# A change to a kernel

A Trainium2 kernel in raw Bass. Each change is traced through the code before it is run; then its result is given, and at the end why.

## The inputs

From the reference program:

~~~python
kernel_name = 'mk_conv_seq_d2_conv_nhwc512_r2_5fb94e'
~~~

The reference program's inputs, by name, type and shape:

~~~text
x: float32 [4, 32, 32, 256]
L0_conv_ln_g: float32 [256]
L0_conv_ln_b: float32 [256]
L0_conv_wq: float32 [256, 256]
L0_conv_bq: float32 [256]
L0_conv_wv: float32 [256, 256]
L0_conv_bv: float32 [256]
L0_conv_dw_w: float32 [256, 1, 7, 7]
L0_conv_dw_b: float32 [256]
L0_conv_pw_w: float32 [2, 256, 1, 1]
L0_conv_mq_w: float32 [256, 256]
L0_conv_mq_b: float32 [256]
L0_conv_mk_w: float32 [256, 256]
L0_conv_mk_b: float32 [256]
L0_conv_mv_w: float32 [256, 256]
L0_conv_mv_b: float32 [256]
L0_conv_mo_w: float32 [256, 256]
L0_conv_mo_b: float32 [256]
L0_conv_mlp_w: float32 [256, 256]
L0_conv_mlp_b: float32 [256]
L1_conv_w_theta: float32 [256, 32]
L1_conv_b_theta: float32 [32]
L1_conv_w_phi: float32 [256, 32]
L1_conv_b_phi: float32 [32]
L1_conv_w_g: float32 [256, 128]
L1_conv_b_g: float32 [128]
L1_conv_w_o: float32 [128, 256]
L1_conv_b_o: float32 [256]
L1_conv_sigma: float32 []
~~~

## The kernel

This version passes the check below. Parts that the changes do not touch are left out, as marked.

~~~python
from contextlib import ExitStack
import numpy as np
import concourse.bass as bass
from concourse import mybir
F32 = mybir.dt.float32
F32R = mybir.dt.float32r
I32 = mybir.dt.int32
ALU = mybir.AluOpType
ACT = mybir.ActivationFunctionType
AX = mybir.AxisListType
P = 128
B, H, W, C = 4, 32, 32, 256
HW = H * W
NT = HW // P
# ... lines 15 to 22 left out
NJ = HW // C
# ... lines 24 to 26 left out
UNITS = NHG * NJ
# ... lines 28 to 75 left out
FRONT_SLOTS = {"qimg0": 0, "qimg1": 1, "conv0": 2, "qh0": 4, "conv1": 3, "off": 4, "kh": 6, "qh1": 7}
FRONT_SLOTS_OF_1 = {"conv0": 1, "conv1": 2, "off": 3, "qh0": 4, "kh": 6, "qh1": 7}
FIRST_STEPS, LAST_STEPS = range(6), range(6, TAPS * TAPS)
def in_front(b, s, stage):
    slots_of = FRONT_SLOTS_OF_1 if b == 0 else FRONT_SLOTS
    return b + 1 < B and slots_of.get(stage) == s
def dense_order():
    order = [("qimg", 0, cb, jp) for cb in range(CB) for jp in range(2)]
    order += [("qh", 0, 0, hg) for hg in range(NHG)] + [("conv", 0, cb) for cb in range(CB)]
    order += [("qh", 0, 1, 0), ("off", 0), ("qh", 0, 1, 1)] + [("qimg", 1, 0, jp) for jp in range(2)]
    order += [("kh", 0)] + [("qimg", 1, 1, jp) for jp in range(2)]
    for b, s in slots():
# ... lines 88 to 93 left out
        if in_front(b, s, "off"):
            order += [("off", n)]
        if s == 0:
            order += [("den", mm)] * fin + [("o", mm, cb, jp) for cb in range(2) for jp in range(2)] * fin
            order += [("qimg", n, 0, jp) for jp in range(2)] * in_front(b, s, "qimg0")
# ... lines 99 to 107 left out
        if in_front(b, s, "conv0"):
            order += [("conv", n, 0)]
        if in_front(b, s, "conv1") and s == 2:
# ... lines 111 to 113 left out
        if in_front(b, s, "qh1"):
# ... lines 115 to 117 left out
        if in_front(b, s, "conv1") and s == 3:
            order += [("conv", n, 1)]
        if in_front(b, s, "qimg1"):
# ... lines 121 to 125 left out
        if in_front(b, s, "qh0"):
# ... lines 127 to 131 left out
        if in_front(b, s, "kh"):
# ... lines 133 to 163 left out
def build(nc, a, out):
# ... lines 165 to 168 left out
    with ctx:
# ... lines 170 to 204 left out
        xa = sb("xa", [P, NT, C])
        xln = sb("xln", [P, NT, C])
# ... lines 207 to 221 left out
        st1 = sb("st1", [P, NT, 6])
        mv1 = sb("mv1", [P, NT, 2])
        rs1 = sb("rs1", [P, NT])
# ... lines 225 to 232 left out
        z_all = sb("z_all", [P, 2, 2, NJ, C])
        z = [z_all[:, k] for k in range(2)]
        zn = sb("zn", [P, NJ, C])
        st2 = st1
        mv2 = sb("mv2", [P, NT, 2])
        rs2 = sb("rs2", [P, NT])
# ... lines 239 to 245 left out
        rd1 = sb("rd1", [P, NT])
# ... lines 247 to 287 left out
        ln1_stat = signal("ln1_stat", NT)
        ln1_aggr = signal("ln1_aggr", NT)
        ln1_log = signal("ln1_log", 1)
        ln1_dev = signal("ln1_dev", 1)
        ln1_scaled = signal("ln1_scaled", NT)
        xln_ready = signal("xln_ready", NT)
# ... lines 294 to 309 left out
        ln2_stat = signal("ln2_stat", NT)
        ln2_aggr = signal("ln2_aggr", NT)
        ln2_log = signal("ln2_log", 2)
        ln2_dev = signal("ln2_dev", 2)
        zn_done = signal("zn_done", NT)
# ... lines 315 to 380 left out
        def norm_tile(b, cb):
            return xa[:, 0:NJ] if b == B - 1 and cb else zn[:]
# ... lines 383 to 390 left out
        def by_rows_of(ps):
            return ps.rearrange("p a s -> p (a s)").rearrange("p (q j) -> p j q", j=NJ)
# ... lines 393 to 397 left out
        def _(sp):
            def load_a(b):
                if b:
                    sp.wait_ge(xln_ready.sem, xln_ready.at(b - 1, NT))
                rows = x_rows[b].rearrange("(t p) c -> p t c", p=P)
                for half in range(2):
                    sp.dma_start(xa[:, half * NJ:(half + 1) * NJ], rows[:, half * NJ:(half + 1) * NJ]
                                 ).then_inc(xa_in[half].sem, 16)
            def load_z(b):
# ... lines 407 to 414 left out
                sp.dma_start(z[b % 2], x_rows[b].rearrange("(k p j) c -> p k j c", k=2, j=NJ)).then_inc(z_in.sem, 16)
# ... lines 416 to 449 left out
            def store(b):
                rows = out_rows[b].rearrange("(k p j) c -> p k j c", k=2, j=NJ)
# ... lines 452 to 456 left out
            def slot(b, s):
                n, mm = b + 1, b - 2
                cur, front, fin = b < B, n < B, 0 <= mm < B
                if in_front(b, s, "qimg1"):
# ... lines 461 to 471 left out
                if in_front(b, s, "conv0") and b:
# ... lines 473 to 475 left out
                if in_front(b, s, "kh"):
# ... lines 477 to 497 left out
        def _(pe):
# ... lines 499 to 546 left out
            def q_image(b, cb):
                for jp in range(2):
                    ps = open_bank(dense, "qimg", b, cb, jp)
                    if cb == 0:
                        pe.wait_ge(xln_ready.sem, xln_ready.at(b, (jp + 1) * NJ))
# ... lines 552 to 570 left out
            def offsets(b):
                ps = open_bank(dense, "off", b)
                pe.wait_ge(conv_done.sem, conv_done.at(b, 1))
                read_by(dense, "conv", b, 1)
                for st in range(2):
                    for kt in range(CB):
                        ins = pe.matmul(ps[:, 0, 2 * st:2 * st + 2], gel[:, kt, st * P:(st + 1) * P], pw_c[:, kt:4:2],
                                        start=kt == 0, stop=kt == 1)
                close_bank(ins, dense, "off", b)
            def queries(b, half, groups=range(NHG)):
                for hg in groups:
                    ps = open_bank(dense, "qh", b, half, hg)
                    for kt in range(2):
                        ins = pe.matmul(ps[:].rearrange("p a s -> p (a s)"), w_qh[:, kt, hg * P:(hg + 1) * P],
                                        xln_tile(b)[:, kt:NT:2, half * P:(half + 1) * P], start=kt == 0, stop=kt == 1)
# ... lines 586 to 655 left out
            def turn_rows(b, cb):
                for kt in range(CB):
                    ps = open_bank(dense, "znt", b, cb, kt)
                    if kt == 0:
                        pe.wait_ge(zn_done.sem, zn_done.at(b, (cb + 1) * NJ))
                    for j in range(NJ):
# ... lines 662 to 666 left out
                    ps = open_bank(dense, "mlp", b, cb, jp)
                    if jp == 0:
                        read_by(dense, "znt", b, cb, 0)
                        read_by(dense, "znt", b, cb, 1)
                    for jj in range(2):
                        j = 2 * jp + jj
                        for kt in range(CB):
                            pe.matmul(ps[:, jj, :], turned_tile(b)[:, kt, cb * HALF + j * P:cb * HALF + (j + 1) * P],
                                      mlp[:, kt, :], start=kt == 0, stop=False)
                        ins = pe.matmul(ps[:, jj, :], ones_r[:], mlpb_hl[:], start=False, stop=True)
                    close_bank(ins, dense, "mlp", b, cb, jp)
            def turn_output(b, cb):
                for kt in range(CB):
                    ps = open_bank(dense, "yt", b, cb, kt)
                    if kt == 0:
                        pe.wait_ge(y_done.sem, y_done.at(b, 2 * cb + 2))
                    for j in range(NJ):
                        ins = pe.transpose(ps[:, j // 2, (j % 2) * P:(j % 2 + 1) * P],
                                           z[b % 2][:, cb, j, kt * P:(kt + 1) * P], ident)
                    close_bank(ins, dense, "yt", b, cb, kt)
            def project1(b, name, w, lh):
                ps = open_bank(dense, name, b, lh)
                for kt in range(CB):
                    read_by(dense, "yt", b, lh, kt)
                    ins = pe.matmul(ps[:].rearrange("p a s -> p (a s)"), w[:, kt, :],
                                    turned_tile(b)[:, kt, lh * HALF:(lh + 1) * HALF], start=kt == 0, stop=kt == 1)
                close_bank(ins, dense, name, b, lh)
            def scores1(b, lh):
                if lh == 0:
                    pe.wait_ge(ph_step.sem, ph_step.at(b, 4))
                    pe.wait_ge(th_lo.sem, th_lo.at(b, 2))
                open_bank(s_ring, "s1", b, lh)
                for n in range(4):
                    ins = pe.matmul(ps_s[:, n, :], th_st[0:96, n * S_ + lh * P:n * S_ + (lh + 1) * P],
                                    ph_st[0:96, :], start=True, stop=True)
                close_bank(ins, s_ring, "s1", b, lh)
            def max_rows1(b):
                ps = open_bank(dense, "mxt1", b)
                for lh in range(2):
                    read_by(s_ring, "s1", b, lh)
                    ins = pe.transpose(ps[0:4, 0, lh * P:(lh + 1) * P], mx1[:, lh, :], ident)
                close_bank(ins, dense, "mxt1", b)
            def shifted1(b, lh):
                if lh == 0:
                    pe.wait_ge(max1_in.sem, max1_in.at(b, 2))
                open_bank(t_ring, "t1", b, lh)
                for mt in range(2):
                    ins = pe.matmul(ps_t[:, 2 * mt:2 * mt + 2, :].rearrange("p a s -> p (a s)"),
                                    ph_st[0:98, mt * P:(mt + 1) * P], th_st[0:98, lh * HALF:(lh + 1) * HALF],
                                    start=True, stop=True)
                close_bank(ins, t_ring, "t1", b, lh)
            def project_g(b):
                ps = open_bank(dense, "gwo", b)
                pe.wait_ge(g_bias.sem, g_bias.at(b, 1))
                for mt in range(2):
                    ins = pe.matmul(ps[:, mt, :], g_pool[:, mt * P:(mt + 1) * P], w_o[:], start=True, stop=True)
                close_bank(ins, dense, "gwo", b)
            def sums1(b):
                ps = open_bank(dense, "den", b)
                for lh in range(2):
                    read_by(t_ring, "t1", b, lh)
                for mt in range(2):
                    for q in range(4):
                        rows = turned_tile(b)[:, mt].rearrange("p (cb j q r) -> p q cb j r", cb=2, q=4, j=NJ)[:, q]
                        ins = pe.matmul(ps[32 * q:32 * q + 32, 0, :], ones[:], rows, start=mt == 0, stop=mt == 1)
                close_bank(ins, dense, "den", b)
            def mix1(b, cb):
                for jp in range(2):
                    ps = open_bank(dense, "o", b, cb, jp)
                    if cb == 0 and jp == 0:
                        read_by(dense, "gwo", b)
                    for jj in range(2):
                        j = 2 * jp + jj
                        for mt in range(2):
                            ins = pe.matmul(ps[:, jj, :],
                                            turned_tile(b)[:, mt, cb * HALF + j * P:cb * HALF + (j + 1) * P],
                                            gwo[:, mt, :], start=mt == 0, stop=mt == 1)
                    close_bank(ins, dense, "o", b, cb, jp)
            def slot(b, s):
                n, m, mm = b + 1, b - 1, b - 2
# ... lines 747 to 752 stand in the diff
                    scores(b, s, 0)
                if unit_of(b, s, 2):
# ... lines 755 to 761 stand in the diff
                    mix1(mm, 0)
                    mix1(mm, 1)
                if s == 0 and cur:
                    scores(b, s, 0)
                if s == 0 and b == 0:
                    value_rows(b)
                if in_front(b, s, "qimg0"):
                    q_image(n, 0)
                if s == 0 and post:
                    turn_rows(m, 0)
                if s == 1 and post:
                    mlp_rows(m, 0)
                if s == 2 and cur and b:
                    value_rows(b)
                if s == 3 and post:
                    project(m, 1, 0)
                    project(m, 1, 1)
                    project1(m, "tp", w_tp, 0)
                if s == 4 and post:
                    turn_rows(m, 1)
                if in_front(b, s, "conv0"):
                    conv(n, 0, FIRST_STEPS if b == 0 else range(TAPS * TAPS))
                if in_front(b, s, "conv1") and b == 0:
                    conv(n, 1, FIRST_STEPS)
                if s == 6 and post:
                    project1(m, "tp", w_tp, 1)
                    project1(m, "g", w_g, 1)
                if s == 7 and post:
                    max_rows1(m)
                    project_g(m)
                if cur:
                    scores(b, s, 1)
                if unit_of(b, s, 2):
                    shifted(*unit_of(b, s, 2), 1)
                if in_front(b, s, "conv0") and b == 0:
                    conv(n, 0, LAST_STEPS)
                if in_front(b, s, "conv1"):
                    conv(n, 1, LAST_STEPS if b == 0 else range(TAPS * TAPS))
                if in_front(b, s, "qimg1"):
                    q_image(n, 1)
                if s == 2 and post:
                    turn_output(m, 0)
                if s == 3 and post:
                    project1(m, "g", w_g, 0)
                if in_front(b, s, "qh0"):
                    queries(n, 0)
                if s == 4 and post:
                    mlp_rows(m, 1)
                if s == 5 and post:
                    turn_output(m, 1)
                if s == 6 and post:
                    scores1(m, 0)
                if in_front(b, s, "kh"):
                    keys(n)
                if s == 6 and post:
                    scores1(m, 1)
                if s == 7:
                    if b == 0:
                        for_rest.wait(pe)
                    for lh in range(2):
                        project(b, 0, lh)
                        if post:
                            shifted1(m, lh)
            for_q.wait(pe)
            turn_weights(wq, ps_s[:, 0:2, :])
            setup_queries()
            q_image(0, 0)
            setup_vectors()
            q_image(0, 1)
            setup_bias()
            pe.wait_ge(setup_act, A_QUERY)
            queries(0, 0)
            pe.wait_ge(setup_pool, P_CONV)
            conv(0, 0)
            pe.wait_ge(setup_pool, P_CONV + 1)
            conv(0, 1)
            queries(0, 1, [0])
            offsets(0)
            queries(0, 1, [1])
            setup_values()
# ... lines 842 to 891 left out
        def _(act):
# ... lines 893 to 901 left out
            def row_deviation(b):
                with_exp()
                act.wait_ge(ln1_aggr.sem, ln1_aggr.at(b, NT))
# ... lines 905 to 907 left out
            def residual_deviation(b, cb):
                with_exp()
                rows = slice(cb * NJ, (cb + 1) * NJ)
                act.wait_ge(ln2_aggr.sem, ln2_aggr.at(b, (cb + 1) * NJ))
# ... lines 912 to 924 left out
            def offset_tanh(b):
                with_gelu()
                ps = await_bank(act, dense, "off", b)
                drain(act.activation(pos[:], ps[:, 0, 0:4], ACT.Tanh), dense, "off", b)
# ... lines 929 to 977 left out
            def output_turned(b, cb):
                for kt in range(CB):
                    ps = await_bank(act, dense, "yt", b, cb, kt)
                    drain(act.activation(
                        turned_tile(b)[:, kt, cb * HALF:(cb + 1) * HALF].rearrange("p (q j) -> p q j", j=NJ),
                        ps[:].rearrange("p a (c q) -> p q (a c)", c=2), ACT.Copy), dense, "yt", b, cb, kt)
            def theta_hi(b, lh):
                ps = await_bank(act, dense, "tp", b, lh)
                act.activation(th_st[0:3 * C8, lh * HALF:(lh + 1) * HALF].rearrange("p (j q) -> p j q", j=NJ),
# ... lines 987 to 997 left out
            def slot(b, s):
# ... lines 999 to 1002 left out
                if in_front(b, s, "off"):
                    offset_tanh(n)
                if in_front(b, s, "qh1"):
# ... lines 1006 to 1029 left out
                if in_front(b, s, "qh0"):
                    query_hi(n, 0)
                if in_front(b, s, "conv1"):
# ... lines 1033 to 1038 left out
                if in_front(b, s, "kh"):
# ... lines 1040 to 1110 left out
        def _(dve):
# ... lines 1112 to 1143 left out
            def row_stats(b, tiles=range(NT)):
                for t in tiles:
                    if t % NJ == 0:
                        dve.wait_ge(xa_in[t // NJ].sem, xa_in[t // NJ].at(b, 1))
                    dve.bn_stats(st1[:, t, :], xa[:, t, :]).then_inc(ln1_stat.sem, 1)
                if NT - 1 not in tiles:
                    return
                dve.wait_ge(ln1_stat.sem, ln1_stat.at(b, NT))
                for t in range(NT):
                    dve.bn_aggr(mv1[:, t, :], st1[:, t, :]).then_inc(ln1_aggr.sem, 1)
            def row_scale(b, tiles):
                if 0 in tiles:
                    dve.wait_ge(ln1_aggr.sem, ln1_aggr.at(b, NT))
# ... lines 1157 to 1159 left out
            def row_shift(b, tiles):
                dve.wait_ge(ln1_dev.sem, ln1_dev.at(b, 1))
                if b >= 2 and 0 in tiles:
                    for hg in range(NHG):
                        await_bank(dve, dense, "qh", 0 if b == 2 else b - 1, 1, hg)
                for t in tiles:
                    dve.wait_ge(ln1_scaled.sem, ln1_scaled.at(b, t + 1))
                    dve.scalar_tensor_tensor(xln_tile(b)[:, t, :], xa[:, t, :], rs1[:, t:t + 1], lnb_all[:],
                                             ALU.mult, ALU.add).then_inc(xln_ready.sem, 1)
            def row_norm(b, tiles):
                row_scale(b, tiles)
                row_shift(b, tiles)
# ... lines 1172 to 1197 left out
            def positions(b):
                k = dense.use("off", b)
                dve.wait_ge(k.drained, k.done)
                dve.scalar_tensor_tensor(pos[:], pos[:], POS_SCALE, refs, ALU.mult, ALU.add).then_inc(pos_step.sem, 1)
                dve.wait_ge(pos_step.sem, pos_step.at(b, 1))
                dve.tensor_scalar(base[:], pos[:], -0.5, 0.0, ALU.add, ALU.max).then_inc(pos_step.sem, 1)
                dve.wait_ge(pos_step.sem, pos_step.at(b, 2))
                dve.tensor_scalar(base[:], base[:], float(W - 2), ROUND, ALU.min, ALU.add).then_inc(pos_step.sem, 1)
                dve.wait_ge(pos_step.sem, pos_step.at(b, 3))
                dve.tensor_scalar(base[:], base[:], ROUND, None, ALU.subtract).then_inc(pos_step.sem, 1)
                dve.wait_ge(pos_step.sem, pos_step.at(b, 4))
                dve.scalar_tensor_tensor(rows[:], base[:, 0:4:2], float(W), base[:, 1:4:2], ALU.mult,
                                         ALU.add).then_inc(pos_step.sem, 1)
                dve.wait_ge(pos_step.sem, pos_step.at(b, 5))
                for below in range(2):
                    dve.tensor_scalar(row_of[:, below, :], rows[:], float(b * HW + below * W), float(C), ALU.add,
                                      ALU.mult).then_inc(row_done.sem, 1)
# ... lines 1215 to 1272 left out
            def residual(b, cb):
# ... lines 1274 to 1284 left out
                first, last = cb * NJ, (cb + 1) * NJ
# ... lines 1286 to 1288 left out
            def residual_norm(b, cb):
# ... lines 1290 to 1293 left out
                    dve.wait_ge(y_done.sem, y_done.at(b - 1, 4))
                for j in range(NJ):
                    n = cb * NJ + j
                    dve.tensor_scalar(norm_tile(b, cb)[:, j, :], z[b % 2][:, cb, j, :], mv2[:, n, 0:1], rs2[:, n:n + 1],
                                      ALU.subtract, ALU.mult).then_inc(zn_done.sem, 1)
            def outputs(b, cb):
                for jp in range(2):
                    k = dense.use("mlp", b, cb, jp)
                    part = z[b % 2][:, cb, 2 * jp:2 * jp + 2, :]
                    dve.wait_ge(k.drained, k.done)
                    dve.tensor_tensor(part, part, norm_tile(b, cb)[:, 2 * jp:2 * jp + 2, :], ALU.add).then_inc(y_done.sem, 1)
            def pooled(src, dst):
                return dve.tensor_reduce(
                    dst.rearrange("p (y x) -> p y x", x=W // 2),
                    src.rearrange("p a s -> p (a s)").rearrange("p (y i x k) -> p y x i k", i=2, k=2, x=W // 2),
                    AX.XY, ALU.max)
            def theta_phi(b, lh):
                ps = await_bank(dve, dense, "tp", b, lh)
                dve.wait_ge(th_hi.sem, th_hi.at(b, lh + 1))
                mid_rows, n = slice(C8, 2 * C8), slice(lh * HALF, (lh + 1) * HALF)
                part = th_st[mid_rows, n].rearrange("p (j q) -> p j q", j=NJ)
                dve.scalar_tensor_tensor(part, by_rows_of(ps[mid_rows]), bth_c[mid_rows], part.bitcast(F32), ALU.add,
                                         ALU.subtract).then_inc(th_lo.sem, 1)
                drain(pooled(ps[3 * C8:4 * C8], ph_pool[:, lh * P:(lh + 1) * P]), dense, "tp", b, lh)
            def g_rows(b, lh):
                ps = await_bank(dve, dense, "g", b, lh)
                drain(pooled(ps[:], g_pool[:, lh * P:(lh + 1) * P]), dense, "g", b, lh)
            def phi_parts(b):
                for lh in range(2):
                    k = dense.use("tp", b, lh)
                    dve.wait_ge(k.drained, k.done)
                bias = bph_c[2 * C8:3 * C8]
                for row in range(3):
                    dve.tensor_scalar(ph_st[row * C8:(row + 1) * C8], ph_pool, bias, None,
                                      ALU.add).then_inc(ph_step.sem, 1)
                dve.wait_ge(ph_step.sem, ph_step.at(b, 3))
                lo = ph_st[2 * C8:3 * C8]
                dve.scalar_tensor_tensor(lo, ph_pool, bias, lo.bitcast(F32), ALU.add,
                                         ALU.subtract).then_inc(ph_step.sem, 1)
            def g_biased(b):
                for lh in range(2):
                    k = dense.use("g", b, lh)
                    dve.wait_ge(k.drained, k.done)
                dve.tensor_scalar(g_pool[:], g_pool[:], bg_c, None, ALU.add).then_inc(g_bias.sem, 1)
            def maxima1(b, lh):
                await_bank(dve, s_ring, "s1", b, lh)
                drain(dve.tensor_reduce(mx1[:, lh, :], ps_s[:], AX.X, ALU.max), s_ring, "s1", b, lh)
            def maxima1_lo(b):
                ps = await_bank(dve, dense, "mxt1", b)
                dve.wait_ge(max1_hi.sem, max1_hi.at(b, 1))
                drain(dve.tensor_tensor(mx1_t[:, 1, :], ps[0:4, 0, :], mx1_t[:, 0, :].bitcast(F32), ALU.subtract),
                      dense, "mxt1", b)
            def g_projected(b):
                ps = await_bank(dve, dense, "gwo", b)
                drain(dve.tensor_tensor(gwo[:], ps[:], over_rows(bo_all, 2), ALU.add), dense, "gwo", b)
            def result_rows(b, cb):
                for jp in range(2):
                    ps = await_bank(dve, dense, "o", b, cb, jp)
                    for jj in range(2):
                        j = 2 * jp + jj
                        n = cb * NJ + j
                        part = z[b % 2][:, cb, j, :]
                        ins = dve.scalar_tensor_tensor(part, ps[:, jj, :], rd1[:, n:n + 1], part, ALU.mult, ALU.add)
                    drain(ins, dense, "o", b, cb, jp)
            def result(b):
                ps = await_bank(dve, dense, "den", b)
                drain(dve.transpose(rden1, ps[:, 0, :]), dense, "den", b)
                k = dense.use("den", b)
                dve.wait_ge(k.drained, k.done)
                dve.reciprocal(rd1[:], rden1[:, 0:S_:32]).then_inc(rd1_step.sem, 1)
                dve.wait_ge(rd1_step.sem, rd1_step.at(b, 1))
                dve.tensor_scalar(rd1[:], rd1[:], sigma[:], None, ALU.mult).then_inc(rd1_step.sem, 1)
                dve.wait_ge(rd1_step.sem, rd1_step.at(b, 2))
                result_rows(b, 0)
            def slot(b, s):
                n, m, mm = b + 1, b - 1, b - 2
                cur, front, post, fin = b < B, n < B, 0 <= m < B, 0 <= mm < B
                if unit_of(b, s, 1):
                    maxima_lo(*unit_of(b, s, 1))
                if in_front(b, s, "qh1"):
                    query_lo(n, 1)
                if s and cur:
# ... lines 1376 to 1382 stand in the diff
                if s == 0 and fin:
                    result(mm)
                    result_rows(mm, 1)
                if s == 0 and cur:
                    maxima(b, s, 0)
# ... lines 1388 to 1394 stand in the diff
                if in_front(b, s, "conv0"):
                    conv_out(n, 0)
                if s == 3 and post:
                    residual(m, 1)
                    theta_phi(m, 0)
                if s == 6 and post:
                    theta_phi(m, 1)
                    phi_parts(m)
                if s == 7 and post:
                    maxima1_lo(m)
                if s == 7 and post:
                    g_projected(m)
                if cur:
                    maxima(b, s, 1)
                if s == 6 and post:
                    maxima1(m, 0)
                if s == 3 and post:
                    g_rows(m, 0)
                if in_front(b, s, "qh0"):
                    query_lo(n, 0)
                if s == 3 and post:
                    residual_norm(m, 1)
                if in_front(b, s, "off"):
                    corner_weights(n)
                if s == 4 and b and n + 1 < B:
                    row_stats(n + 1)
                if s in (3, 4) and b == 0:
                    row_stats(n + 1, range(NJ) if s == 3 else range(NJ, NT))
                if s == 5 and n + 1 < B:
                    row_scale(n + 1, range(NT) if b else range(NJ))
                if s == 6 and post:
                    g_rows(m, 1)
                    g_biased(m)
                if in_front(b, s, "kh"):
                    key_lo(n)
                if s == 6 and b == 0:
                    row_scale(n + 1, range(NJ, NT))
                if s == 6 and post:
                    maxima1(m, 1)
                if s == 7 and cur:
                    if b == 0:
# ... lines 1436 to 1442 stand in the diff
                normalise(m, UNITS - 3)
                result(m - 1)
                normalise(m, UNITS - 2)
                result_rows(m - 1, 1)
                normalise(m, UNITS - 1)
                residual(m, 1)
                outputs(m, 0)
                residual_norm(m, 1)
                theta_phi(m, 0)
                g_rows(m, 0)
                outputs(m, 1)
                theta_phi(m, 1)
                phi_parts(m)
                maxima1(m, 0)
                g_rows(m, 1)
                g_biased(m)
                maxima1(m, 1)
                maxima1_lo(m)
                g_projected(m)
                result(m)
                result_rows(m, 1)
            row_stats(0)
            for_norm.wait(dve)
            row_norm(0, range(NJ))
            row_norm(0, range(NJ, NT))
            setup_orders()
            for_image.wait(dve)
            dve.wait_ge(setup_pool, P_QPAD1)
            q_image(0, 0)
            setup_columns()
            q_image(0, 1)
            setup_bias()
            bias_row_parts()
            dve.wait_ge(setup_dve, D_BIAS)
            query_lo(0, 0)
            conv_out(0, 0)
            row_stats(1)
            row_scale(1, range(NT))
            for_q.wait(dve)
            positions(0)
            corner_weights(0)
            row_shift(1, range(NT))
            query_lo(0, 1)
            sampled(0)
            q_image(1, 0)
            setup_values()
            key_lo(0)
            q_image(1, 1)
            for b, s in slots():
                slot(b, s)
            tail(B - 1)
        @block.gpsimd
        def _(pool):
            def bias_rows(b):
                pool.wait_ge(z_in.sem, z_in.at(b, 1))
                for half in range(2):
                    for jp in range(2):
                        part = z[b % 2][:, half, 2 * jp:2 * jp + 2, :]
                        pool.tensor_tensor(part, part, over_rows(mob_all, 2), ALU.add).then_inc(z_biased.sem, 1)
            def max_row(b, u):
                hg, c0 = unit_at(u)
                for part in range(2):
                    if part == 0:
                        pool.wait_ge(max_hi.sem, max_hi.at(b, u + 1))
                    else:
                        k = dense.use("mxt", b, u)
                        pool.wait_ge(k.drained, k.done)
                    pool.dma_start(q_st[96 + part:97 + part, hg * HQ:(hg + 1) * HQ, c0:c0 + S_].bitcast(F32),
                                   mx_t[32 * part:32 * part + HQ, u % 2, :].bitcast(F32)).then_inc(max_in[u % 2].sem, 16)
            def outputs(b, cb):
                for jp in range(2):
                    k = dense.use("mlp", b, cb, jp)
                    part = z[b % 2][:, cb, 2 * jp:2 * jp + 2, :]
                    pool.wait_ge(k.drained, k.done)
                    pool.tensor_tensor(part, part, norm_tile(b, cb)[:, 2 * jp:2 * jp + 2, :], ALU.add).then_inc(y_done.sem, 1)
            def sampled(b):
                pool.wait_ge(ramp_step.sem, ramp_step.at(b, 6))
                for st in range(2):
                    pool.wait_ge(corners_in[st].sem, corners_in[st].at(b, 2))
                    if st == 0:
# ... lines 1523 to 1556 left out
            def slot(b, s):
# ... lines 1558 to 1560 left out
                if in_front(b, s, "off"):
# ... lines 1562 to 1585 left out
            pool.wait_ge(xln_ready.sem, xln_ready.at(0, NT))
# ... lines 1587 to 1624 left out
~~~

## The check

Each version is built for the chip and then run in the instruction-level simulator with its race detector on. The run must end, and the outputs must be finite and agree with the reference within bounds. A version can fail by a data race, a semaphore race, a deadlock, NaN or inf, wrong values, a read of memory that it has not written, or a refusal by the build. The simulator fills memory that was never written with NaN and refuses most reads of bytes that still belong to an earlier tile.

## Change 1, to the kernel above

~~~diff
--- before.py
+++ after.py
@@ -747,6 +747,8 @@
                 cur, post, fin = b < B, 0 <= m < B, 0 <= mm < B
                 if unit_of(b, s, 1):
                     max_rows(*unit_of(b, s, 1))
+                if in_front(b, s, "off") and b:
+                    offsets(n)
                 if in_front(b, s, "qh1"):
                     queries(n, 1)
                 if s and cur:
@@ -755,7 +757,7 @@
                     shifted(*unit_of(b, s, 2), 0)
                 if unit_of(b, s, 3):
                     values(*unit_of(b, s, 3))
-                if in_front(b, s, "off"):
+                if in_front(b, s, "off") and b == 0:
                     offsets(n)
                 if s == 0 and fin:
                     sums1(mm)
@@ -1376,7 +1378,7 @@
                     maxima(b, s, 0)
                 if s == 2 and in_front(b, 1, "qimg1"):
                     q_image(n, 1)
-                if in_front(b, s, "off"):
+                if in_front(b, s, "off") and b == 0:
                     positions(n)
                 if unit_of(b, s, 3):
                     normalise(*unit_of(b, s, 3))
@@ -1388,7 +1390,8 @@
                 if s == 0 and post:
                     residual_norm(m, 0)
                 if in_front(b, s, "qimg0"):
-                    row_shift(n, range(NJ, NT))
+                    if b >= 2:
+                        row_shift(n, range(NJ, NT))
                     q_image(n, 0)
                 if s == (2 if b else 0) and cur:
                     value_rows(b)
@@ -1436,7 +1439,7 @@
                         for_rest.wait(dve)
                     residual(b, 0)
                 if s == 7 and n + 1 < B:
-                    row_shift(n + 1, range(NJ))
+                    row_shift(n + 1, range(NJ) if b else range(NT))
             def tail(m):
                 maxima_lo(m, UNITS - 1)
                 residual_norm(m, 0)
~~~

### Trace

1. The hunks, in order.
- PE `slot`, first hunk: adds `offsets(n)` for b ≥ 1 just after `max_rows`. It touches dense bank ("off", n), `conv_done`, `gel`, `pw_c`.
- PE `slot`, second hunk: the old `offsets(n)` stays only for b == 0.
- DVE `slot`, third hunk: `positions(n)` runs only for b == 0. It touches `pos`, `base`, `rows`, `row_of`, `pos_step`, `row_done`.
- DVE, fourth hunk: `row_shift(n, range(NJ, NT))` at slot 0 runs only for b ≥ 2. It touches `xln_ready`, `xln_tile`, `xa`.
- DVE, fifth hunk: at s == 7 with b == 0, `row_shift(2, ...)` covers all NT tiles instead of NJ.

2. Constants: HW = 1024, NT = 8, NJ = 4, B = 4. `in_front(b, s, "off")` needs b + 1 < 4. It holds at s == 3 for b = 0, and at s == 4 for b = 1 and b = 2. It never holds for b = 3.

3. Third hunk: which calls of `positions` remain? The prologue has `positions(0)`, and slot (0, 3) gives `positions(1)`. Before the change, slots (1, 4) and (2, 4) gave `positions(2)` and `positions(3)`. The diff adds no call elsewhere. The DVE `slot` is printed, partly through the diff's context, and holds no other `positions`. `tail` holds none either. Images 2 and 3 therefore get no positions.

4. What goes with the removed block, per image:
- the wait `dve.wait_ge(k.drained, k.done)` on ("off", b);
- five `pos_step` increments, with waits `pos_step.at(b, 1)` to `pos_step.at(b, 5)`;
- two `row_done` increments;
- the writes of `pos`, `base`, `rows` and `row_of`.

After slot (0, 3), `row_done` has had 4 increments, two for each of images 0 and 1, and the printed lines give it no more. `pos_step` has had 10 from `positions`.

5. Who needs these? `corner_weights(n)` still runs under `in_front(b, s, "off")` at (1, 4) and (2, 4). Pool `sampled(b)` waits on `pool.wait_ge(corners_in[st].sem, corners_in[st].at(b, 2))`, and the pool `slot` keeps its `in_front(b, s, "off")` branch. The body of `corner_weights`, that branch and the declaration of `row_done` are left out. The printed lines show the convention: their signals are waited on with `.at(b, k)`, a value indexed by image. `row_done` has no wait inside `positions`, so its consumer is another reader of `row_of`. A wait at `row_done.at(2, k)` asks for more than the 4 increments of images 0 and 1, and the diff touches no waiter. That wait cannot be met, so the waiting engine stops at image 2.

6. The stop spreads. PE `keys(2)` and the later attention for image 2 depend on the sampled rows, and the stores depend on those. If a consumer had no such wait, ACT `offset_tanh(2)` would still rewrite `pos`, but `base`, `rows` and `row_of` would keep the values of image 1. That would be stale indices, and still a failure.

7. Fourth and fifth hunks: does `xln_ready` keep its count?
- The prologue gives image 0 through `row_norm` (8) and image 1 through `row_shift(1, range(NT))` (8).
- `FRONT_SLOTS_OF_1` has no "qimg0", so slot (0, 0) makes no call.
- Slot (0, 7) now gives image 2 tiles 0–7, total 24.
- Slot (1, 0) skips.
- Slot (1, 7) gives image 3 tiles 0–3, total 28.
- Slot (2, 0) gives tiles 4–7, total 32.

Each tile is counted once, in order.

8. Is the earlier write of tiles 4–7 of image 2 ordered? `row_scale(2, range(NJ, NT))` ran at (0, 6), and each tile waits on `ln1_scaled.at(b, t + 1)`. Against PE's readers of the old `xln` contents, `if b >= 2 and 0 in tiles` awaits ("qh", 0, 1, hg), the prologue's last `queries` of image 0. That wait precedes all eight writes. If `xln_tile(2)` aliased image 1's tile, the untouched writes of tiles 0–3 would need image 1's bank, and the code names image 0. The guard thus covers tiles 4–7 too. `load_a(3)` waits on `xln_ready.at(2, NT)`, which is now reached earlier and still after the reads of `xa`.

9. First and second hunks: does the PE order still match `dense_order`? That list is unchanged. `offsets(2)` now opens its bank at (1, 4) ahead of `scores`, `shifted` and `values`; "qh1" sits at slot 7 and does not meet it. Whether `values` uses the dense ring, and where it stands in the order, is in lines left out. The wait `conv_done.at(2, 1)` refers to conv0 at slot 2, which PE issued earlier. No fault is shown by the printed lines.

10. Forecast. The moved `offsets` is uncertain but shows no fault, and the `row_shift` counts close. The missing `positions(2)` and `positions(3)` hold on every schedule. They leave `row_done` and `pos_step` short of the values for image 2. The first failure expected is a wait that is never met near slot (1, 4), which is a deadlock. Stale indices rank second.

Verdict before the run: it deadlocks (chance of passing: 3 in 100).

### Result

The version deadlocked.

~~~text
DeadlockException: Deadlock detected!
simulate(): machine quiescent with 23 timeline(s) still parked — deadlock:
  Core 0: PL is stuck at I-5167 (RegisterMove, just before kernel.py:1556): row_done (Sem132) is 4 and must be >= 5. Everything found on this c
~~~

## Trying a fix

Steps 3 to 5 found this fault. The third hunk leaves `positions(n)` only for b == 0, so `row_done` (Sem132) holds at 4, and Pool waits for 5, the first increment of `positions(2)`. The call must return for b of 1 and 2.

~~~diff
--- before.py
+++ after.py
@@ -1379,5 +1379,5 @@
                 if s == 2 and in_front(b, 1, "qimg1"):
                     q_image(n, 1)
-                if in_front(b, s, "off") and b == 0:
+                if in_front(b, s, "off"):
                     positions(n)
                 if unit_of(b, s, 3):
~~~

Slots (1, 4) and (2, 4) again run `positions`, which takes `row_done` to 8 and orders `pos` by the drained wait. The earlier `offsets(n)` on PE and the wider `row_shift` stay. The main risk: the left-out part of `dense_order` may place "off" after a use that PE now makes later. The new order of `row_shift` weighs less, since its counts close. Chance of passing: 82 in 100.

The patched version passed the check.

The run confirms that restoring the call for b of 1 and 2 removes the deadlock; the patched version was not run on a chip. The patch cures the fault and gives up only the third hunk. The moved `offsets(n)` and the wider `row_shift` stay, but no run tested either alone. The forecast's worry about `dense_order` was a guess at left-out lines.

## Why change 1 failed

The rule comes from the code and the message: every value waited on needs its producing increments still issued. Before the change, the unrestricted `positions(n)` supplied them for images 2 and 3, together with the writes of `row_of`.

A chip would hang too (not run): the increments do not exist on any schedule, and the Trainium skill, "Debugging Trainium Hangs", lists unsatisfiable semaphore waits as a cause of hangs.

The trace in hindsight. Steps 3 to 5 decided it, and they hold.

Step 5 inferred the waiter from left-out lines; the message confirms that Pool was the waiter. Step 8 guessed at `xln_tile`, whose definition is left out. Step 9 tied `conv_done.at(2, 1)` to conv0 without the declaration or increments being printed, a guess. Step 6's fallback of stale indices was not run.

The patched version keeps the moved `offsets(n)` and both `row_shift` edits, so the doubts of steps 8 and 9 raise no failure in the simulator.

To carry over. When a change narrows a call's condition, list the loop trips that still make the call. Then recount the increments of each semaphore in that block against the highest value that any engine waits for.
